# A change to a kernel

A Trainium2 kernel in raw Bass. Each change is traced through the code before it is run; then its result is given, and at the end why.

## The inputs

From the reference program:

~~~python
kernel_name = 'mk_gnn_resnorm_d4_gnn_r64_a272b0'
~~~

The reference program's inputs, by name, type and shape:

~~~text
x: float32 [100000, 48]
src: int32 [50000]
dst: int32 [50000]
edge_attr_48: float32 [50000, 48]
edge_type_8: int32 [50000]
edge_weight: float32 [50000]
edge_weight1: float32 [50000, 1]
L0_gnn_eps: float32 [1]
L2_gnn_weight1: float32 [8, 48, 48]
L2_gnn_weight2: float32 [8, 48, 48]
L2_gnn_bias1: float32 [48]
L2_gnn_bias2: float32 [48]
L3_gnn_theta_w: float32 [48, 48]
L3_gnn_theta_b: float32 [48]
L3_gnn_phi_w: float32 [48, 48]
L3_gnn_phi_b: float32 [48]
~~~

## The kernel

This version passes the check below. Parts that the changes do not touch are left out, as marked.

~~~python
import concourse.bass as bass
from concourse import mybir
from contextlib import ExitStack
F32, I32, F16, BF16 = mybir.dt.float32, mybir.dt.int32, mybir.dt.float16, mybir.dt.bfloat16
ALU, ACT, AX = mybir.AluOpType, mybir.ActivationFunctionType, mybir.AxisListType
N, E, F, R = 100000, 50000, 48, 8
P, T = 128, 4
GE = P * T
U = 4
LU = (4, 4, 2)
NG = -(-E // (GE * U)) * U
NT = NG // U
EP = NG * GE
NC = (NG + 2) * T
RC = R * F // P
# ... lines 16 to 21 stand in the diff
MAIN = HP // 16 * 16
assert HP * LINE == N and ROWS * CHUNKS == LINE and CHUNKS % U == 0
NW = 3 * F + 3
# ... lines 25 to 31 stand in the diff
LW = 52352
LZ = 15 * LW // P
OFF = EP + 1
TW, PW, MW = 4 * F + 1, 2 * F + 1, 2 * F + 3
# ... lines 36 to 40 left out
def wait(eng, sem, value):
    if not isinstance(value, int) or value > 0:
        eng.wait_ge(sem, value)
class Chain:
    def __init__(self, eng, sem, per):
        self.eng, self.sem, self.per = eng, sem, per
    def turn(self, n):
        self.base, self.count = n * self.per, 0
# ... lines 49 to 60 left out
    def sem(self, name):
        self.made.append(self.enter_context(self.nc.semaphore(name)))
        return self.made[-1]
# ... lines 64 to 67 left out
                def _(sp):
                    for s in self.made:
                        sp.sem_clear(s)
# ... lines 71 to 73 left out
def gnn(nc, a, out):
    ctx = ExitStack()
    with ctx:
        def sb(name, shape, dt=F32):
            return ctx.enter_context(nc.sbuf_tensor(name, shape, dt))
        def pair(name, shape, dt=F32):
            return [sb(f"{name}{b}", shape, dt) for b in range(2)]
        def sem(name):
            return ctx.enter_context(nc.semaphore(name))
# ... lines 83 to 89 left out
        lone_rows = edges[0:EP * PW].rearrange("(e w) -> e w", w=PW)
# ... lines 91 to 97 left out
        parent_rows = dram("parent_rows", (EP + 2 * GE, PW))
# ... lines 99 to 101 left out
        lists = dram("lists", (15, LW))
        onehot = dram("onehot", (R + 1, EP))
        onehot_list = dram("onehot_list", (R, EP))
# ... lines 105 to 111 left out
        w1 = sb("w1", [RK, R * F])
# ... lines 113 to 115 left out
        pm = sb("pm", [F, F])
        pmt = sb("pmt", [RK, XL])
        thi = sb("thi", [F + 2, F])
        eps0 = sb("eps0", [P, 1])
        c = sb("c", [P, 1])
        c2 = sb("c2", [P, 1])
        bm = sb("bm", [P, 1])
        lneps = sb("lneps", [P, 1])
        eps100 = sb("eps100", [P, 1])
        zrow = sb("zrow", [1, TW])
        less = sb("less", [1, 1])
        iota1 = sb("iota1", [P, GE])
        far = sb("far", [P, T])
        src = sb("src", [P, NC], I32)
        outf = sb("outf", [P, NC])
        real = sb("real", [P, NC])
        w9 = sb("w9", [P, NC])
# ... lines 133 to 138 stand in the diff
            return table[bass.ds(g * GE + base, GE), :].rearrange("(p t) f -> p (t f)", t=T)
        def cells(table, g, base, c0, c1):
            return table[bass.ds(g * GE + base, GE), c0:c1].rearrange("(p t) f -> p t f", t=T)
# ... lines 142 to 145 left out
        pe_turn, pool_turn, sp_turn = sem("pe_turn"), sem("pool_turn"), sem("sp_turn")
        def slots(name, shape, dt=F32, n=U, scope=ctx):
            return [scope.enter_context(nc.sbuf_tensor(f"{name}{s}", shape, dt)) for s in range(n)]
        ib = slots("ib", [P, 2 * T], I32)
        kb = slots("kb", [MW, GE])
        scan = slots("scan", [MW, GE], n=2)
        cr = slots("cr", [P, T, 3], n=2)
        bank = [ctx.enter_context(nc.psum_tensor(f"bank{b}", [P, GE], F32)) for b in range(8)]
# ... lines 154 to 157 left out
        def loops(u):
            def turns(eng, body, n=NG // u):
                for i in range(2):
                    for s in range(u):
                        body(i, s)
                with eng.Fori(2, n) as i:
                    for s in range(u):
                        body(i, s)
            def turns_of(eng, k):
                return eng.value_load(count[k][0:1, 0:1], min_val=0, max_val=NG // u - 3) + 3
# ... lines 168 to 172 left out
            def part(work, i, s, k, end=None):
                if (end is not None and k <= end) or (end is None and not begun(i, s, k)):
                    return
                work(*back(i, s, k))
            def drained(eng, body, depth, n=NG // u):
                turns(eng, body, n)
                for j in range(depth):
                    body(n + j // u, j % u, j)
            return turns, turns_of, back, begun, part, drained
        turns, turns_of, back, begun, part, drained = loops(U)
        def flat(rows_sb):
            return rows_sb[:, :, :].rearrange("p t f -> p (t f)")
        def to_columns(dst_ps, rows_sb, w=F, c0=0):
            for t in range(T):
                last = nc.tensor.transpose(slot(dst_ps[0:w, :], t), rows_sb[:, t, c0:c0 + w], ident[:, :])
            return last
# ... lines 189 to 236 left out
        with ExitStack() as scope:
# ... lines 238 to 248 left out
            s_kind, s_hot, s_w1, s_pm, s_const, s_col, s_chain, s_ei, s_keep, s_rows, s_ends, s_first, s_carry = (
                sem(n) for n in ("s_kind", "s_hot", "s_w1", "s_pm", "s_const", "s_col", "s_chain", "s_ei", "s_keep",
# ... lines 251 to 255 left out
            with nc.Block() as block:
                @block.sync
                def _(sp):
# ... lines 259 to 264 left out
                    for t, n in consts:
# ... lines 266 to 272 stand in the diff
                    sp.dma_start(pmt[RK - 1:RK, RS:XL], a["below"]).then_inc(s_const, 16)
                    for t, n in wide_consts:
                        sp.dma_start(t[:, :], a[n].partition_broadcast(P)).then_inc(s_const, 16)
# ... lines 276 to 278 left out
                    sp.dma_start(firsts[0][0:1, 0:NG], line_first[0].rearrange("(o g) -> o g", o=1)).then_inc(s_first, 16)
                    sp.wait_ge(s_ends, 2)
                    sp.dma_start(line_first[1].rearrange("(o g) -> o g", o=1), firsts[1][0:1, 1:NG + 1]).then_inc(s_carry, 16)
# ... lines 282 to 286 left out
                    sp.wait_ge(s_hot, 1)
# ... lines 288 to 294 stand in the diff
                    sp.wait_ge(s_first, 32)
                    sp.wait_ge(s_carry, 32)
                @block.gpsimd
                def _(pool):
                    nc.gpsimd.iota(at_i[:, :], pattern=[[1, GE]], base=1, channel_multiplier=GE).then_inc(s_ei, 1)
                    nc.gpsimd.iota(steps_i[:, :], pattern=[[1, LINE]], base=0, channel_multiplier=0).then_inc(s_ei, 1)
                    nc.gpsimd.iota(ei[:, :], pattern=[[GE, NG + 2], [1, T]], base=1, channel_multiplier=T).then_inc(s_ei, 1)
                    nc.gpsimd.iota(one_i[:, :], pattern=[[1, GE]], base=1, channel_multiplier=0).then_inc(s_ei, 1)
                @block.vector
                def _(dve):
                    dc = Chain(dve, s_chain, 38).turn(0)
                    nc.vector.memset(w1[:, :], 0.0)
                    nc.vector.memset(w2[:, :, :], 0.0)
                    nc.vector.memset(pmt[:, :], 0.0).then_inc(s_w1, 1)
# ... lines 309 to 366 left out
                    dve.wait_ge(s_const, 16 * (len(consts) + len(wide_consts) + 6))
# ... lines 368 to 375 left out
                    nc.vector.tensor_tensor(pm[:, :], phi[:, :], theta[:, :], ALU.subtract).then_inc(s_pm, 1)
                    dve.wait_ge(s_carry, 32)
# ... lines 378 to 383 stand in the diff
                nc.gpsimd.indirect_dma_start(
                    out=xdst[:, k * F:(k + 1) * F], out_offset=None, in_=a["x"],
                    in_offset=bass.IndirectOffsetOnAxis(ap=dstc[:, k:k + 1], axis=0)).then_inc(done, 16)
        with Scope(nc) as scope:
# ... lines 388 to 390 left out
            flat_lists = lists.rearrange("k l -> (k l)").rearrange("(q l) -> q l", l=LZ)
# ... lines 392 to 394 left out
            run_end_c = sc("run_end_c", [P, NG * T])
# ... lines 396 to 399 left out
            rest, line_pos, high_pos = sc("rest", [P, NG * T * 5]), sc("line_pos", [HP, LINE]), sc("high_pos", [HP, LINE], BF16)
            s_fixed, s_term = scope.sem("h_fixed"), scope.sem("h_term")
            s_zeros, s_fill, s_list, s_ends, s_endc, s_mark, s_hots, s_count, s_upto, s_below, s_fin, s_turn = (
                scope.sem(f"h_{n}") for n in ("zeros", "fill", "list", "ends", "endc", "mark", "hots", "count", "upto",
                                              "below", "fin", "turn"))
            with nc.Block() as block:
                @block.sync
                def _(sp):
# ... lines 408 to 414 left out
                    sp.dma_start(upper_rows[0:1, :], zrow[:, 0:PW]).then_inc(s_fill, 16)
                    sp.dma_start(edges[EP * PW:(EP + 1) * PW].rearrange("(o w) -> o w", o=1), zrow[:, 0:PW]).then_inc(s_fill, 16)
# ... lines 417 to 421 left out
                    sp.wait_ge(s_list, 64)
# ... lines 423 to 428 stand in the diff
                        g = i * 2 + b
                        wait(act, s_hots, g - 1)
                        nc.scalar.copy(marks[b][:, :], col(line_at, g)).then_inc(s_mark, 1)
# ... lines 432 to 434 left out
                    with act.Fori(2, NG // 2) as i:
# ... lines 436 to 438 left out
                    nc.scalar.copy(fixed[:, 0:NG * T * 5].rearrange("p (c w) -> p c w", w=5)[:, :, 0], run_end_c[:, :]).then_inc(s_fixed, 1)
# ... lines 440 to 502 left out
        with Scope(nc) as scope:
# ... lines 504 to 507 left out
            no, nd, nq = ([sc(f"{n}{b}", [HP, ROWS, F]) for b in range(2)] for n in ("no", "nd", "nq"))
# ... lines 509 to 515 stand in the diff
                scope.sem(f"n_{n}") for n in ("c1", "c2", "q1", "q2", "v1", "v2", "v3", "v4", "s1", "s2", "s3", "s4", "x3", "o",
                                              "pc", "xc", "a1", "a3", "a4", "a6", "a7"))
# ... lines 518 to 522 left out
            with nc.Block() as block:
# ... lines 524 to 534 left out
                    def body(i, s, end=None):
                        part(store, i, s, 1, end)
# ... lines 537 to 542 left out
                def _(act):
# ... lines 544 to 556 left out
                    def keep_x(i, s):
                        act.wait_ge(s_nx[s], 32 * i + 32)
                        wait(act, s_tw[s], 32 * i)
                        nc.scalar.copy(wt[s][:, :, 0:F], nx[s][:, :, :]).then_inc(s_xc, 1)
                    def ends_of(i, s):
                        nc.scalar.copy(wt[s][:, :, NW - 2:NW], node_pos[:, bass.ds((i * U + s) * ROWS, ROWS), :]).then_inc(s_pc, 1)
# ... lines 563 to 571 left out
                        part(lambda *at: square(*at, s_c2, s_q2), i, s, 3, end)
# ... lines 573 to 579 stand in the diff
                def _(dve):
# ... lines 581 to 640 left out
        with Scope(nc) as scope:
            def st(name, w, n=2):
                return slots(name, [P, T, w], n=n, scope=scope)
# ... lines 644 to 653 left out
            psT, psR, psC = bank[0:2], [wide(z, MW) for z in bank[2:4]], bank[4:6]
# ... lines 655 to 686 left out
                    def body(i, s, end=None):
                        part(load, i, s, 0, end)
                        part(store, i, s, 4, end)
                        part(store_list, i, s, 6, end)
# ... lines 691 to 738 left out
                    def body(i, s, end=None):
                        part(relued, i, s, 0, end)
                        part(from_rows, i, s, 1, end)
                        part(run_std, i, s, 1, end)
                        part(unpack, i, s, 3, end)
# ... lines 744 to 781 left out
                    def body(i, s, end=None):
                        part(columns, i, s, 0, end)
                        part(pack_up, i, s, 2, end)
                        part(sums, i, s, 0, end)
# ... lines 786 to 853 left out
        def prepare_moves(q, k, made, key_row, out_row):
            (now, before, after, keep, pen, kind), hot, (total, extra), (s_in, s_total, s_out, s_cnt, s_keep, s_end, s_hot) = made
            q.dma_start(total[:, :], cr[1][P - 1:P, T - 1, 2:3]).then_inc(s_total, 16)
            for tile, o in ((now, 1), (before, 0), (after, 2)):
                q.dma_start(tile[:, :], lines_of(lists[key_row:key_row + 1, o:o + EP])).then_inc(s_in, 16)
            if k == 0:
                q.dma_start(kind[:, :], lines_of(lists[5:6, 1:1 + EP])).then_inc(s_in, 16)
            q.wait_ge(s_keep, 1)
            q.dma_start(lines_of(list_keep[k][0:1, :]), keep[:, :]).then_inc(s_out, 16)
            if k == 0:
                q.dma_start(lines_of(list_keep[k][1:2, :]), pen[:, :]).then_inc(s_out, 16)
                for r in range(R):
                    q.wait_ge(s_hot, r + 2)
                    q.dma_start(lines_of(onehot_list[r:r + 1, :]), hot[r][:, :]).then_inc(s_out, 16)
            q.wait_ge(s_end, 3)
            q.dma_start(lines_of(lists[out_row:out_row + 1, 1:1 + EP]), after[:, :]).then_inc(s_out, 16)
        def prepare_end(q, k, made):
            q.wait_ge(made[3][2], 16 * (2 if k else 3 + R))
        def prepare_lines(dve, k, made):
            (now, before, after, keep, pen, kind), hot, (total, extra), (s_in, s_total, s_out, s_cnt, s_keep, s_end, s_hot) = made
            dve.wait_ge(s_total, 16)
            nc.vector.tensor_scalar(extra[:, :], total[:, :], float(GE * LU[k] - 1 - 3 * GE * LU[k]), 0.0, ALU.add, ALU.max).then_inc(s_cnt, 1)
# ... lines 876 to 882 stand in the diff
            nc.vector.tensor_scalar(pen[:, :], keep[:, :], 1.0, LOW, ALU.subtract, ALU.mult).then_inc(s_keep, 1)
            nc.vector.tensor_tensor(after[:, :], after[:, :], now[:, :], ALU.is_equal).then_inc(s_end, 1)
            if k == 0:
                nc.vector.tensor_scalar(now[:, :], now[:, :], 1.0, None, ALU.subtract).then_inc(s_hot, 1)
                for r in range(R):
# ... lines 888 to 890 left out
            nc.vector.scalar_tensor_tensor(out=after[:, :], in0=after[:, :], scalar=FAR, in1=now[:, :], op0=ALU.mult, op1=ALU.max).then_inc(s_end, 1)
# ... lines 892 to 896 left out
                    def _(sp):
                        prepare_moves(sp, k, made, key_row, out_row)
                        prepare_end(sp, k, made)
                    @block.vector
                    def _(dve):
                        prepare_lines(dve, k, made)
        with Scope(nc) as scope:
            def st(name, w, n=2):
# ... lines 905 to 911 stand in the diff
            xT = slots("bxT", [RK, GE], scope=scope)
            nb, kp = slots("nb", [F, GE], scope=scope), slots("kp", [XL, GE], scope=scope)
            hm = [slots(f"hm{b}", [P, GE], n=RC, scope=scope) for b in range(2)]
            mw, sc, dT = (slots(n, [w, GE], n=2, scope=scope) for n, w in (("mw", F), ("sc", XL), ("dT", RS)))
            big = {k: sets(("by", "bd", "bq"), [P, T, F], k) for k in (2, 3, 4)}
            few = {k: sets(("bm", "bu", "br", "bs"), [P, T], k) for k in (2, 3, 4)}
            psT, psH, psM, psR, psD = bank[0], bank[2:5], bank[5], wide(bank[6], P), bank[7]
            psTh = wide(bank[7], F)
            s_xa, s_ls, s_oh, s_nb, s_kb, s_kp, s_x2w, s_x3w, s_rtw = (
                [scope.sem(f"b_{n}{s}") for s in range(U)] for n in (
                    "xa", "ls", "oh", "nb", "kb", "kp", "x2w", "x3w", "rtw"))
            s_o = [sem(f"b_o{s}") for s in range(U)]
            parent_no, parent = slots("parent_no", [P, T], scope=scope), st("parent", PW, U)
            s_pg = [sem(f"b_pg{s}") for s in range(U)]
            s_pn, s_pw = ([scope.sem(f"b_{n}{s}") for s in range(U)] for n in ("pn", "pw"))
            s_pi = scope.sem("b_pi")
            (s_ones, s_cols, s_xT, s_h, s_h1, s_m, s_mw, s_scan2, s_scan3, s_rows, s_rc, s_rb, s_d, s_dT, s_th,
             s_x2, s_x3, s_xo, s_y4, s_own) = (scope.sem(f"b_{n}") for n in (
                 "ones", "cols", "xT", "h", "h1", "m", "mw", "scan2", "scan3", "rows", "rc", "rb", "d", "dT", "th",
                 "x2", "x3", "xo", "y4", "own"))
# ... lines 932 to 937 stand in the diff
                def _(sp):
                    sp.wait_ge(s_ones, 1)
                    def load(i, s):
                        g = i * U + s
# ... lines 942 to 952 stand in the diff
                        sp.dma_start(kb[s][0:F, :], edge_keep[0:1, bass.ds(g * GE, GE)].to_broadcast([F, GE])).then_inc(s_kb[s], 16)
                        wait(sp, s_scan3, g - U + 1)
                        sp.dma_start(kp[s][RS:XL, :], edge_keep[1:2, bass.ds(g * GE, GE)].to_broadcast([F, GE])).then_inc(s_kp[s], 16)
                    def store_x2(i, s):
                        g = i * U + s
                        sp.wait_ge(s_x2, g + 1)
                        sp.dma_start(rows(layer[2], g, OFF + 1), flat(x2d[s])).then_inc(s_x2w[s], 16)
                    def store_rt(i, s):
# ... lines 961 to 963 left out
                        sp.dma_start(cells(run_rows, g, 1, PW, TW), rt[s][:, :, :]).then_inc(s_rtw[s], 16)
                    def store_x3(i, s):
                        g = i * U + s
# ... lines 967 to 996 stand in the diff
                    def square(k, i, s):
# ... lines 998 to 1004 left out
                    def copy_x(i, s):
# ... lines 1006 to 1012 stand in the diff
                        wait(act, s_th, g - 1)
                        nc.scalar.copy(dT[b][0:F, :], psD[0:F, :]).then_inc(s_dT, 1)
                    def hidden(i, s):
                        g, b = i * U + s, s % 2
                        wait(act, s_m, g - 1)
                        for q in range(RC):
                            act.wait_ge(s_h, RC * g + q + 1)
                            nc.scalar.activation(hm[b][q][:, :], psH[q][:, :], ACT.Relu, bias=bias1[:, q:q + 1]).then_inc(s_h1, 1)
                    def copy_rows(i, s):
# ... lines 1022 to 1024 left out
                        wait(act, s_rtw[s], 16 * i)
                        nc.scalar.copy(rt[s][:, :, F:2 * F], psR[:, :, RS:XL]).then_inc(s_rc, 1)
                    def number(i, s):
# ... lines 1028 to 1036 stand in the diff
                        part(hidden, i, s, 0, end)
# ... lines 1038 to 1040 left out
                        part(lambda *at: root(4, *at), i, s, 3, end)
# ... lines 1042 to 1048 stand in the diff
                    bound = pool.to_reg(N - 1)
                    def scatter(i, s):
# ... lines 1051 to 1057 left out
                    def fetch(i, s):
                        pool.wait_ge(s_pi, i * U + s + 1)
                        wait(pool, s_pw[s], 16 * i)
# ... lines 1061 to 1080 stand in the diff
                        wait(pe, s_mw, g)
                        wait(pe, s_scan3, g)
                        pe.sem_inc(pe_turn, 1)
                        nc.tensor.matmul(psM[0:XL, :], pmt[:, :], xT[s][:, :], start=True, stop=False)
                        for q in range(RC):
                            last = nc.tensor.matmul(psM[0:XL, :], w2[:, q, :], hm[b][q][:, :], start=False, stop=q == RC - 1)
# ... lines 1087 to 1093 left out
                    def first(i, s):
                        g = i * U + s
                        pe.wait_ge(s_xT, g + 1)
                        pe.wait_ge(s_oh[s], (i + 1) * 16)
# ... lines 1098 to 1108 left out
                    def sums(i, s):
# ... lines 1110 to 1114 left out
                        to_rows(psR, sc[b], XL).then_inc(s_rows, 1)
                    def body(i, s, end=None):
                        part(columns, i, s, 0, end)
                        part(second, i, s, 1, end)
                        part(cols_d, i, s, 3, end)
                        part(first, i, s, 0, end)
                        part(own, i, s, 3, end)
                        part(sums, i, s, 1, end)
                    pe.wait_ge(s_ones, 1)
                    drained(pe, body, 3)
                @block.vector
# ... lines 1126 to 1133 stand in the diff
                    last.then_inc(s_ones, 1)
                    prepare_lines(dve, 0, first_list)
# ... lines 1136 to 1237 left out
                    def _(sp):
                        for z in tables:
                            sp.dma_start(z[0:1, :], zrow[:, 0:z.shape[1]]).then_inc(s_row, 16)
                        sp.wait_ge(s_row, 16 * len(tables))
                    @block.vector
                    def _(dve):
                        for z in clear:
                            nc.vector.memset(z[:, :], 0)
        def level(k, table):
# ... lines 1247 to 1251 left out
            turns, turns_of, back, begun, part, drained = loops(U)
            with Scope(nc) as scope:
                def st(name, w, n=2):
                    return slots(f"l{k}_{name}", [P, T, w], n=n, scope=scope)
# ... lines 1256 to 1271 left out
                psT, psR, psC = bank[0:2], [wide(z, wm) for z in bank[2:4]], bank[4:6]
# ... lines 1273 to 1277 left out
                with nc.Block() as block:
# ... lines 1279 to 1390 left out
                    def _(pool):
                        n = turns_of(pool, k)
                        bound = pool.to_reg(EP)
                        def fetch(i, s):
# ... lines 1395 to 1403 left out
                        def scatter(i, s):
# ... lines 1405 to 1412 left out
                        def body(i, s, end=None):
                            part(fetch, i, s, 0, end)
                            if k == 1:
                                part(scatter, i, s, late, end)
# ... lines 1417 to 1442 left out
                        def body(i, s, end=None):
                            part(columns, i, s, 0, end)
                            if k < 2:
                                part(pack_up, i, s, packs, end)
                            part(sums, i, s, 0, end)
# ... lines 1448 to 1497 left out
                        def body(i, s, end=None):
                            part(message, i, s, 0, end)
                            part(run_end, i, s, 1, end)
                            part(add_up, i, s, 0, end)
# ... lines 1502 to 1511 left out
        def steps(runs):
            U = LU[2]
            turns, turns_of, back, begun, part, drained = loops(U)
            with Scope(nc) as scope:
                def st(name, n=2):
                    return slots(name, [P, T, F], n=n, scope=scope)
# ... lines 1518 to 1525 left out
                s_stage, s_msg, s_cols, s_scan, s_rows, s_rb, s_acc, s_obs = (
                    se(n) for n in ("stage", "msg", "cols", "scan", "rows", "rb", "acc", "obs"))
                psT, psR = bank[0:2], [wide(z, F) for z in bank[2:4]]
                with nc.Block() as block:
# ... lines 1530 to 1542 left out
                            def body(i, s, end=None):
                                part(load, i, s, 0, end)
                                part(store, i, s, 2, end)
# ... lines 1546 to 1552 left out
                    def _(act):
                        n = turns_of(act, 2)
                        m = n * U
                        def one(k, source, target, mode):
# ... lines 1557 to 1559 left out
                            def number(i, s):
                                nc.scalar.copy(ob[s][:, :], col(oi2, i * U + s)).then_inc(s_obs, 1)
# ... lines 1562 to 1568 left out
                            def body(i, s):
                                stage(i + (s + 2) // U, (s + 2) % U)
                                if mode == "end":
                                    wait(act, s_o[s], i * 16 * T)
                                    number(i, s)
                                if mode != "first":
                                    unload(i, s)
# ... lines 1576 to 1581 left out
                    def _(pool):
# ... lines 1583 to 1585 left out
                        def one(k, source, target, mode):
                            def fetch(i, s):
                                g = i * U + s
                                wait(pool, s_msg, k * m + g - U + 1)
                                pool.wait_ge(s_stage, k * (m + 2) + g + 1)
                                pool.sem_inc(pool_turn, 1)
                                for ins in gather(s, source, gb, F):
                                    ins.then_inc(s_g[s], 16)
                            def scatter(i, s):
# ... lines 1595 to 1602 left out
                            def body(i, s, end=None):
                                part(fetch, i, s, 0, end)
                                if mode == "end":
                                    part(scatter, i, s, 2, end)
# ... lines 1607 to 1667 left out
                            def body(i, s, end=None):
                                part(message, i, s, 0, end)
                                part(epilogue, i, s, 1, end)
                                part(add_up, i, s, 0, end)
# ... lines 1672 to 1696 left out
        with Scope(nc) as scope:
# ... lines 1698 to 1703 left out
            with nc.Block() as block:
# ... lines 1705 to 1717 left out
                    def body(i, s, end=None):
                        part(load, i, s, 0, end)
                        part(store, i, s, 3, end)
# ... lines 1721 to 1735 left out
                    def body(i, s, end=None):
                        part(root, i, s, 1, end)
                        part(square, i, s, 0, end)
                    drained(act, body, 1, n)
                @block.vector
                def _(dve):
# ... lines 1742 to 1758 left out
                    def scaled(i, s):
# ... lines 1760 to 1763 left out
                        ln.count = 1
                        ln.then(nc.vector.reciprocal(r[:, :], std[:, :]))
                        nc.vector.tensor_tensor(xd(g), d[:, :, :], mid(r[:, :], T), ALU.mult).then_inc(s_xd, 1)
                    def body(i, s, end=None):
                        part(square_sum, i, s, 1, end)
                        part(scaled, i, s, 1, end)
                        part(add, i, s, 0, end)
                    drained(dve, body, 1, n)
# ... lines 1772 to 1778 stand in the diff
            big, few = norm_tiles(scope, "cn", 0)
            psT, psR, psH, psM = bank[0:2], [wide(z, F) for z in bank[2:4]], bank[4:7], bank[7]
            s_kb, s_oh, s_nb, s_sg = ([scope.sem(f"c_{n}{s}") for s in range(U)] for n in ("kb", "oh", "nb", "sg"))
            s_g = [sem(f"c_g{s}") for s in range(U)]
            s_x3 = [scope.sem(f"c_x3{b}") for b in range(2)]
            (s_gap, s_stage, s_cols, s_xT, s_h, s_h1, s_m, s_mw, s_scan, s_rows, s_sum, s_epi, s_xd, s_var, s_std) = (
                scope.sem(f"c_{n}") for n in ("gap", "stage", "cols", "xT", "h", "h1", "m", "mw", "scan", "rows",
                                              "sum", "epi", "xd", "var", "std"))
            with nc.Block() as block:
                @block.sync
                def _(sp):
                    n = turns_of(sp, 0)
                    sp.wait_ge(s_gap, 1)
# ... lines 1792 to 1798 stand in the diff
                        sp.dma_start(kb[s][0:F, :], list_keep[0][0:1, bass.ds(g * GE, GE)].to_broadcast([F, GE])).then_inc(s_kb[s], 16)
                        wait(sp, s_sum, g - U + 1)
                        sp.dma_start(sg[s][:, :, :], cells(held, g, 0, 0, F)).then_inc(s_sg[s], 16)
                    def store(i, s):
                        g = i * U + s
                        sp.wait_ge(s_xd, g + 1)
                        sp.dma_start(rows(layer[3], g, 1), XD[:, bass.ds(g * T * F, T * F)]).then_inc(s_x3[s % 2], 16)
                    def body(i, s, end=None):
                        part(load, i, s, 0, end)
                        part(store, i, s, 3, end)
                    drained(sp, body, 3, n)
                    for b in range(2):
                        sp.wait_ge(s_x3[b], 32 * n)
                    sp.sem_inc(sp_turn, 1)
# ... lines 1813 to 1831 left out
                    def body(i, s, end=None):
                        if end is None:
                            stage(i + (s + 2) // U, (s + 2) % U)
                        part(hidden, i, s, 0, end)
                        part(root, i, s, 2, end)
# ... lines 1837 to 1841 left out
                def _(pool):
                    n = turns_of(pool, 0)
                    def body(i, s):
                        g = i * U + s
                        wait(pool, s_cols, g - U + 1)
                        pool.wait_ge(s_stage, g + 1)
                        pool.sem_inc(pool_turn, 1)
                        for ins in gather(s, layer[2], gb, F):
                            ins.then_inc(s_g[s], 16)
                    turns(pool, body, n)
                @block.tensor
                def _(pe):
# ... lines 1854 to 1868 left out
                    def columns(i, s):
                        g = i * U + s
                        pe.wait_ge(s_g[s], (i + 1) * 16 * T)
                        wait(pe, s_xT, g - 1)
                        pe.sem_inc(pe_turn, 1)
                        to_columns(psT[s % 2], gb[s]).then_inc(s_cols, 1)
                    def first(i, s):
                        g = i * U + s
                        pe.wait_ge(s_xT, g + 1)
                        pe.wait_ge(s_oh[s], (i + 1) * 16)
# ... lines 1879 to 1885 stand in the diff
                        part(sums, i, s, 2, end)
                        part(first, i, s, 0, end)
                    drained(pe, body, 2, n)
                @block.vector
                def _(dve):
                    n = turns_of(dve, 0)
# ... lines 1892 to 1898 stand in the diff
                        y = big[0]
# ... lines 1900 to 1922 left out
                    def body(i, s, end=None):
                        part(weigh, i, s, 1, end)
                        part(add_up, i, s, 1, end)
                        part(epilogue, i, s, 2, end)
                    drained(dve, body, 2, n)
        with Scope(nc) as scope:
            gb, sg = (slots(n, [P, T, F], scope=scope) for n in ("dgb", "dsg"))
            lc = slots("doc", [P, T], scope=scope)
            dT, xT = slots("ddT", [RS, GE], n=2, scope=scope), slots("xT3", [F, GE], n=2, scope=scope)
# ... lines 1932 to 1934 left out
            psT, psR, psM, psD = bank[0:2], [wide(z, F) for z in bank[2:4]], bank[4], bank[5][0:F, :]
# ... lines 1936 to 1941 left out
            with nc.Block() as block:
# ... lines 1943 to 1956 left out
                def _(act):
# ... lines 1958 to 1977 left out
                    def number(i, s):
                        act.wait_ge(s_lc[s], (i + 1) * 16)
                        wait(act, s_o[s], i * 16 * T)
                        nc.scalar.copy(ob[s][:, :], lc[s][:, :]).then_inc(s_obs, 1)
                    def body(i, s, end=None):
                        if end is None:
                            stage(i + (s + 2) // U, (s + 2) % U)
                        part(own, i, s, 0, end)
                        part(copies, i, s, 0, end)
                        part(number, i, s, 2, end)
                        part(root, i, s, 2, end)
# ... lines 1989 to 1993 left out
                def _(pool):
                    n = turns_of(pool, 0)
                    bound = pool.to_reg(N - 1)
                    def fetch(i, s):
                        g = i * U + s
                        wait(pool, s_cols, g - U + 1)
                        pool.wait_ge(s_stage, g + 1)
                        pool.sem_inc(pool_turn, 1)
                        for ins in gather(s, layer[3], gb, F):
                            ins.then_inc(s_g[s], 16)
                    def scatter(i, s):
# ... lines 2005 to 2012 left out
                    def body(i, s, end=None):
                        part(fetch, i, s, 0, end)
                        part(scatter, i, s, 3, end)
# ... lines 2016 to 2047 left out
                    def body(i, s, end=None):
                        part(columns, i, s, 0, end)
                        part(total, i, s, 1, end)
                        part(message, i, s, 0, end)
# ... lines 2052 to 2081 left out
                    def body(i, s, end=None):
                        part(epilogue, i, s, 2, end)
                        part(add_up, i, s, 0, end)
# ... lines 2085 to 2128 left out
~~~

## The check

Each version is built for the chip and then run in the instruction-level simulator with its race detector on. The run must end, and the outputs must be finite and agree with the reference within bounds. A version can fail by a data race, a semaphore race, a deadlock, NaN or inf, wrong values, a read of memory that it has not written, or a refusal by the build. The simulator fills memory that was never written with NaN and refuses most reads of bytes that still belong to an earlier tile.

## Change 1, to the kernel above

~~~diff
--- before.py
+++ after.py
@@ -16,6 +16,7 @@
 XW = F + 1
 HP = 125
 LINE = N // HP
+EARLY = 32
 HALF = LINE // 2
 ROWS = 20
 CHUNKS = LINE // ROWS
@@ -25,7 +26,8 @@
 K3 = 3
 RS = 64
 XL = RS + F
-RK = XL + R + 1
+XB = 2 * F
+RK = XB + R + 1
 ZW = 1920
 FILL = EP * F // P // NT
 assert FILL * NT * P == EP * F
@@ -133,6 +135,7 @@
         fixed3 = sb("fixed3", [P, K3, NG * T * 5], BF16)
         iota_h = sb("iota_h", [P, GE], F16)
         count = [sb(f"count{k}", [1, 1], I32) for k in range(3)]
+        count_b = sb("count_b", [1, 1], I32)
         def col(ap, g):
             return ap[:, bass.ds(g * T, T)]
         def rows(table, g, base=0):
@@ -266,7 +269,7 @@
                         sp.dma_start(t[:], a[n]).then_inc(s_const, 16)
                     sp.wait_ge(s_w1, 1)
                     sp.dma_start(w1[0:F, :], a["w1"]).then_inc(s_const, 16)
-                    sp.dma_start(w1[XL:RK, :], a["apart"]).then_inc(s_const, 16)
+                    sp.dma_start(w1[XB:RK, :], a["apart"]).then_inc(s_const, 16)
                     sp.dma_start(w2[:, :, 0:F], a["w2"]).then_inc(s_const, 16)
                     sp.dma_start(thi[F:F + 1, :], a["theta_b"].partition_broadcast(1)).then_inc(s_const, 16)
                     sp.dma_start(thi[F + 1:F + 2, :], a["phi_b"].partition_broadcast(1)).then_inc(s_const, 16)
@@ -288,7 +291,7 @@
                     for r in range(R):
                         sp.dma_start(onehot[r:r + 1, :].rearrange("o (g e) -> (o g) e", e=GE), hot[r][:, :]).then_inc(s_rows, 16)
                     sp.wait_ge(s_pm, 1)
-                    sp.dma_start(pmt[RS:XL, RS:XL], pm[:, :]).then_inc(s_pm, 16)
+                    sp.dma_start(pmt[F:XB, RS:XL], pm[:, :]).then_inc(s_pm, 16)
                     sp.wait_ge(s_rows, 16 * (2 + R))
                     sp.wait_ge(s_const, 16 * (len(consts) + len(wide_consts) + 6))
                     sp.wait_ge(s_pm, 17)
@@ -378,6 +381,7 @@
                     dc.then(nc.vector.tensor_scalar(ends[0][:, 0:GE], ends[1][:, 0:GE], carry[:, 0:1], None, ALU.min))
                     dve.wait_ge(s_pm, 1)
                     dc.last()
+        s_late = sem("n_late")
         def fetch_dst(g, done):
             for t in range(T):
                 k = g * T + t
@@ -423,6 +427,10 @@
                     for r in (3, 8, 12):
                         sp.dma_start(lists[r:r + 1, 0:1], less[:, :]).then_inc(s_fill, 16)
                     sp.wait_ge(s_fill, 16 * (2 + 3 + 2 + 3))
+                @block.gpsimd
+                def _(pool):
+                    for g in range(EARLY):
+                        fetch_dst(g, s_late)
                 @block.scalar
                 def _(act):
                     def mark(i, b):
@@ -509,7 +517,6 @@
             nm, ns1, ns2, ns3, ns4, nr1, nr2, nr3, nr4, nu1, nu2, nv2, nu3, nu4, nv4 = (
                 sc(n, [HP, ROWS]) for n in ("nm", "ns1", "ns2", "ns3", "ns4", "nr1", "nr2", "nr3", "nr4", "nu1", "nu2", "nv2",
                                             "nu3", "nu4", "nv4"))
-            s_late = sem("n_late")
             s_nx, s_tw = ([scope.sem(f"n_{n}{s}") for s in range(U)] for n in ("nx", "tw"))
             s_ow = [scope.sem(f"n_ow{b}") for b in range(2)]
             (s_c1, s_c2, s_q1, s_q2, s_v1, s_v2, s_v3, s_v4, s_s1, s_s2, s_s3, s_s4, s_x3, s_o, s_pc, s_xc, s_a1, s_a3, s_a4, s_a6, s_a7) = (
@@ -573,7 +580,7 @@
                     drained(act, body, 4, turns_n)
                 @block.gpsimd
                 def _(pool):
-                    for g in range(NG):
+                    for g in range(EARLY, NG):
                         fetch_dst(g, s_late)
                     pool.wait_ge(s_late, NG * 16 * T)
                 @block.vector
@@ -876,7 +883,10 @@
             dve.wait_ge(s_cnt, 1)
             nc.vector.tensor_copy(count[k][:, :], extra[:, :]).then_inc(s_cnt, 1)
             dve.wait_ge(s_cnt, 2)
-            nc.vector.tensor_scalar(count[k][:, :], count[k][:, :], (GE * LU[k]).bit_length() - 1, None, ALU.logical_shift_right)
+            nc.vector.tensor_scalar(count[k][:, :], count[k][:, :], (GE * LU[k]).bit_length() - 1, None, ALU.logical_shift_right).then_inc(s_cnt, 1)
+            if k == 0:
+                dve.wait_ge(s_cnt, 3)
+                nc.vector.tensor_scalar(count_b[:, :], count[k][:, :], NT - 4, None, ALU.min).then_inc(s_cnt, 1)
             dve.wait_ge(s_in, 16 * (4 if k == 0 else 3))
             nc.vector.tensor_tensor(keep[:, :], now[:, :], before[:, :], ALU.is_equal).then_inc(s_end, 1)
             dve.wait_ge(s_end, 1)
@@ -905,7 +915,7 @@
                 return slots(name, [P, T, w], n=n, scope=scope)
             def sets(names, shape, k):
                 return [scope.enter_context(nc.sbuf_tensor(f"{n}{k}_", shape, F32)) for n in names]
-            xa, ls, rt = st("xa", PW, U), st("lsb", XL, U), st("rt", 2 * F, U)
+            xa, ls, rt = st("xa", PW, U), st("lsb", PW, U), st("rt", 2 * F, U)
             x2d, x3d, xo = st("x2d", F, U), st("x3d", F, U), st("xob", F, U)
             ob = slots("ob", [P, T], I32, scope=scope)
             own_row = slots("own_row", [P, T], scope=scope)
@@ -932,6 +942,24 @@
             zeros = scope.enter_context(nc.sbuf_tensor("bzeros", [P, FILL], F32))
             s_fill = scope.sem("b_fill")
             first_list = preparation(0, scope)
+            s_count = first_list[3][3]
+            def listed(eng, body, after, depth):
+                for i in range(2):
+                    for s in range(U):
+                        body(i, s, listed=True)
+                eng.wait_ge(s_count, 4)
+                m = eng.value_load(count_b[0:1, 0:1], min_val=0, max_val=NT - 4) + 3
+                with eng.Fori(2, m) as i:
+                    for s in range(U):
+                        body(i, s, listed=True)
+                after(m)
+                with eng.Fori(m, NT) as i:
+                    for s in range(U):
+                        body(i, s)
+                for j in range(depth):
+                    body(NT + j // U, j % U, j)
+            def part_of(i):
+                return i - 1 if not isinstance(i, int) or i > 0 else NT - 1
             s_cen, s_sq, s_var, s_std, s_ln = ({k: scope.sem(f"b_{n}{k}") for k in (2, 3, 4)} for n in ("cen", "sq", "var", "std", "ln"))
             with nc.Block() as block:
                 @block.sync
@@ -942,11 +970,10 @@
                         wait(sp, s_own, g - U + 1)
                         sp.dma_start(xa[s][:, :, :], cells(upper_rows, g, 1, 0, PW)).then_inc(s_xa[s], 16)
                         wait(sp, s_cols, g - U + 1)
-                        sp.dma_start(ls[s][:, :, 0:F], cells(lone_rows, g, 0, 0, F)).then_inc(s_ls[s], 16)
-                        sp.dma_start(ls[s][:, :, RS:XL], cells(lone_rows, g, 0, F, 2 * F)).then_inc(s_ls[s], 16)
+                        sp.dma_start(ls[s][:, :, :], cells(lone_rows, g, 0, 0, PW)).then_inc(s_ls[s], 16)
                         wait(sp, s_m, g - U + 1)
                         sp.sem_inc(sp_turn, 1)
-                        sp.dma_start(xT[s][XL:RK, :], onehot[:, bass.ds(g * GE, GE)]).then_inc(s_oh[s], 16)
+                        sp.dma_start(xT[s][XB:RK, :], onehot[:, bass.ds(g * GE, GE)]).then_inc(s_oh[s], 16)
                         wait(sp, s_mw, g - U + 1)
                         sp.dma_start(nb[s][:, :], a["norm_row"][bass.ds(g * GE, GE)].partition_broadcast(F)).then_inc(s_nb[s], 16)
                         wait(sp, s_scan2, g - U + 1)
@@ -967,30 +994,42 @@
                         sp.wait_ge(s_x3, g + 1)
                         sp.dma_start(rows(layer[3], g, OFF + 1), flat(x3d[s])).then_inc(s_x3w[s], 16)
                     def load_numbers(i, s):
-                        g = i * U + s
-                        wait(sp, s_pi, g - U + 1)
+                        wait(sp, s_pi, i * U + s - U + 1)
                         sp.sem_inc(sp_turn, 1)
-                        sp.dma_start(parent_no[s][:, :], lists[0:1, bass.ds(g * GE + 1, GE)].rearrange("o (p t) -> (o p) t", t=T)).then_inc(s_pn[s], 16)
+                        sp.dma_start(parent_no[s][:, :], lists[0:1, bass.ds((part_of(i) * U + s) * GE + 1, GE)].rearrange("o (p t) -> (o p) t", t=T)).then_inc(s_pn[s], 16)
                     def store_parents(i, s):
-                        g = i * U + s
                         sp.wait_ge(s_pg[s], (i + 1) * 16 * T)
                         sp.sem_inc(sp_turn, 1)
-                        sp.dma_start(rows(parent_rows, g), flat(parent[s])).then_inc(s_pw[s], 16)
+                        sp.dma_start(rows(parent_rows, part_of(i) * U + s), flat(parent[s])).then_inc(s_pw[s], 16)
+                    def rest_of_parents(m):
+                        for s in range(U):
+                            store_parents(m, s)
+                            sp.wait_ge(s_pw[s], (m + 1) * 16)
+                        sp.sem_inc(sp_turn, 1)
+                        past = turns_of(sp, 0)
+                        for s in range(2):
+                            sp.dma_start(rows(parent_rows, past * U + s), flat(parent[s])).then_inc(s_pw[s], 16)
+                            sp.wait_ge(s_pw[s], (m + 2) * 16)
+                        sp.sem_inc(sp_turn, 1)
                     def clear(i, s):
                         z = (*deep_sum, *layer.values())[s]
                         sp.dma_start(z[0:EP, :].rearrange("(p r) f -> p (r f)", p=P)[:, bass.ds(i * FILL, FILL)], zeros[:, :]).then_inc(s_fill, 16)
-                    def body(i, s, end=None):
+                    def body(i, s, end=None, listed=False):
                         part(load, i, s, 0, end)
-                        part(load_numbers, i, s, 0, end)
+                        if listed:
+                            load_numbers(i + 1, s)
                         part(clear, i, s, 0, end)
-                        part(store_x2, i, s, 2, end)
-                        part(store_rt, i, s, 3, end)
-                        part(store_x3, i, s, 4, end)
-                        part(store_parents, i, s, 5, end)
-                    drained(sp, body, 5)
+                        part(store_x2, i, s, 3, end)
+                        part(store_rt, i, s, 4, end)
+                        part(store_x3, i, s, 5, end)
+                        if listed:
+                            store_parents(i, s)
+                    for s in range(U):
+                        load_numbers(0, s)
+                    listed(sp, body, rest_of_parents, 5)
                     sp.wait_ge(s_fill, 16 * NG)
                     for s in range(U):
-                        for done in (s_x2w, s_rtw, s_x3w, s_pw):
+                        for done in (s_x2w, s_rtw, s_x3w):
                             sp.wait_ge(done[s], 16 * NT)
                 @block.scalar
                 def _(act):
@@ -1006,7 +1045,7 @@
                         g = i * U + s
                         act.wait_ge(s_cols, g + 1)
                         wait(act, s_m, g - U + 1)
-                        nc.scalar.copy(xT[s][0:XL, :], psT[0:XL, :]).then_inc(s_xT, 1)
+                        nc.scalar.copy(xT[s][0:XB, :], psT[0:XB, :]).then_inc(s_xT, 1)
                     def copy_d(i, s):
                         g, b = i * U + s, s % 2
                         act.wait_ge(s_d, g + 1)
@@ -1028,9 +1067,10 @@
                         act.wait_ge(s_pn[s], (i + 1) * 16)
                         wait(act, s_pg[s], i * 16 * T)
                         nc.scalar.copy(ib[s][:, 0:T], parent_no[s][:, :]).then_inc(s_pi, 1)
-                    def body(i, s, end=None):
+                    def body(i, s, end=None, listed=False):
                         part(copy_x, i, s, 0, end)
-                        part(number, i, s, 1, end)
+                        if listed:
+                            number(i + 1, s)
                         part(lambda *at: square(2, *at), i, s, 0, end)
                         part(copy_d, i, s, 3, end)
                         part(lambda *at: root(2, *at), i, s, 0, end)
@@ -1042,7 +1082,9 @@
                         part(copy_rows, i, s, 1, end)
                     prepare_moves(act, 0, first_list, 3, 6)
                     act.wait_ge(s_ones, 1)
-                    drained(act, body, 3)
+                    for s in range(U):
+                        number(0, s)
+                    listed(act, body, lambda m: None, 3)
                     prepare_end(act, 0, first_list)
                 @block.gpsimd
                 def _(pool):
@@ -1061,20 +1103,23 @@
                         pool.sem_inc(pool_turn, 1)
                         for ins in gather(s, upper_rows, parent, PW):
                             ins.then_inc(s_pg[s], 16)
-                    def body(i, s):
-                        fetch(i, s)
-                        scatter(i, s)
-                    turns(pool, body)
+                    def body(i, s, end=None, listed=False):
+                        if listed:
+                            fetch(i + 1, s)
+                        part(scatter, i, s, 3, end)
+                    for s in range(U):
+                        fetch(0, s)
+                    listed(pool, body, lambda m: None, 3)
                     for s in range(U):
                         pool.wait_ge(s_o[s], NT * 16 * T)
                 @block.tensor
                 def _(pe):
                     def columns(i, s):
                         g = i * U + s
-                        pe.wait_ge(s_ls[s], (i + 1) * 32)
+                        pe.wait_ge(s_ls[s], (i + 1) * 16)
                         wait(pe, s_xT, g)
                         pe.sem_inc(pe_turn, 1)
-                        to_columns(psT, ls[s], XL).then_inc(s_cols, 1)
+                        to_columns(psT, ls[s], XB).then_inc(s_cols, 1)
                     def second(i, s):
                         g, b = i * U + s, s % 2
                         pe.wait_ge(s_h1, RC * (g + 1))
@@ -1126,8 +1171,6 @@
                 def _(dve):
                     ln = {k: Chain(dve, s_ln[k], n) for k, n in ((2, 3), (3, 3), (4, 2))}
                     nc.vector.memset(zeros[:, :], 0.0)
-                    for z in ls:
-                        nc.vector.memset(z[:, :, F:RS], 0.0)
                     for b in range(2):
                         nc.vector.memset(sc[b][32:RS, :], 1.0)
                         last = nc.vector.memset(dT[b][32:RS, :], 1.0)
@@ -1772,7 +1815,7 @@
         with Scope(nc) as scope:
             gb = slots("cgb", [P, T, F], scope=scope)
             sg = slots("csg", [P, T, F], scope=scope)
-            xT = slots("xT", [XL + R, GE], scope=scope)
+            xT = slots("xT", [XB + R, GE], scope=scope)
             hm = [slots(f"chm{b}", [P, GE], n=RC, scope=scope) for b in range(2)]
             mw = slots("cmw", [F, GE], n=2, scope=scope)
             nb = slots("cnb", [F, GE], scope=scope)
@@ -1792,7 +1835,7 @@
                     def load(i, s):
                         g = i * U + s
                         wait(sp, s_h, RC * (g - U + 1))
-                        sp.dma_start(xT[s][XL:XL + R, :], onehot_list[:, bass.ds(g * GE, GE)]).then_inc(s_oh[s], 16)
+                        sp.dma_start(xT[s][XB:XB + R, :], onehot_list[:, bass.ds(g * GE, GE)]).then_inc(s_oh[s], 16)
                         wait(sp, s_mw, g - U + 1)
                         sp.dma_start(nb[s][:, :], lists[4:5, bass.ds(g * GE + 1, GE)].to_broadcast([F, GE])).then_inc(s_nb[s], 16)
                         wait(sp, s_scan, g - U + 1)
@@ -1879,7 +1922,7 @@
                         pe.sem_inc(pe_turn, 1)
                         for q in range(RC):
                             wait(pe, s_h1, RC * (g - 1) + q + 1)
-                            nc.tensor.matmul(psH[q][:, :], w1[0:XL + R, q * P:(q + 1) * P], xT[s][:, :], start=True, stop=True).then_inc(s_h, 1)
+                            nc.tensor.matmul(psH[q][:, :], w1[0:XB + R, q * P:(q + 1) * P], xT[s][:, :], start=True, stop=True).then_inc(s_h, 1)
                     def body(i, s, end=None):
                         part(columns, i, s, 0, end)
                         part(second, i, s, 1, end)
@@ -1892,7 +1935,7 @@
                     epi = Chain(dve, s_epi, 5)
                     for x in xT:
                         nc.vector.memset(x[32:RS, :], 0.0)
-                        last = nc.vector.memset(x[RS:XL, :], 0.0)
+                        last = nc.vector.memset(x[RS:XB, :], 0.0)
                     last.then_inc(s_gap, 1)
                     def epilogue(i, s):
                         g = i * U + s
~~~

### Trace

1. Hunks in order.
- `EARLY = 32`.
- `XB = 96`; `RK` goes from 121 to 105.
- New `count_b` [1,1] I32.
- `w1[XB:RK]` takes `apart`; `pmt[F:XB, RS:XL]` takes `pm`.
- `s_late` moves before the h scope. Pool fetches groups 0..31 in the h block and 32..99 in the n block.
- `prepare_lines`: the shift increments `s_cnt`; for k=0 a `min` writes `count_b`.
- `ls` becomes [P,T,97]; new helpers `listed` and `part_of`.
- SP: one `ls` load, onehot into `xT[96:105]`, numbers one turn ahead, parents stored only while listed, `rest_of_parents`, store lags 3/4/5, end waits on `s_pw` gone.
- ACT copies 96 rows; `number(i + 1, s)`.
- Pool fetches ahead and scatters at lag 3.
- PE waits 16 per `ls` turn and transposes 96 columns; the memset of the `ls` gap is gone.
- C scope: `xT` of 104 rows, `w1[0:104]`, memset `x[RS:XB]`.

2. Constants: NG=100, NT=25, EP=51200, GE=512, F=48, PW=97, R=8, RC=3. RK−XB = 9 is the row count of `onehot` (R+1), as RK−XL was before.

3. Feature layout. `ls` is filled by one DMA of columns 0..96 of `lone_rows`, whose width is PW=97. `to_columns(psT, ls[s], XB)` reads columns 0..95, all written. ACT writes `xT[0:96]` from `psT[0:96]`, and the DMA writes rows 96..104, so all 105 rows are written. Is the removed memset missed? It covered columns 48..63, now data. `last` is still bound by the `dT` memset, so `s_ones` still gets its increment. Closed.

4. Weights. `w1` is zeroed, then rows 0..47 and 96..104 are loaded; rows 48..95 stay zero against finite data. `pmt[48:96, 64:112]` is 48 by 48 like `pm`, and faces the second half, now in rows 48..95. Row RK−1=104 still takes `below` and meets the last onehot row. `psM[0:XL]` has K=105 on both operands. The DMA counts on `s_const` do not change. `s_ls` rises by 16 a turn and PE waits `(i + 1) * 16`: one DMA per slot and turn, so full counts agree.

5. C scope. Memsets cover 32..63 and 64..95, the ACT copy covers the first F rows, and the DMA covers 96..103. K is 104 in `w1[0:XB + R]`, rows 96..103 being the first eight of `apart`. The start partitions 32 and 64 span 32 rows each. Closed.

6. Early fetch. Pool issues 32·4=128 indirect DMAs on `s_late`, then 272 more; 400·16=6400 equals `NG * 16 * T`. The only printed wait asks for the full total, so mixed completions cannot fool it. `s_late` comes from `sem`, not `scope.sem`, so the h scope's `sem_clear` does not touch its count. Are `xdst` and `dstc` live in the h scope? Their declarations are left out. `fetch_dst` stands outside both scopes, and the n block started its fetches with no wait. That fits persistent buffers filled earlier, but the writer of `dstc` cannot be seen. This stays a risk, with no printed conflict.

7. Counts. DVE raises `s_cnt` to 1, 2, then 3 by the shift; the `min` waits for 3 and raises it to 4. `first_list[3][3]` is `s_cnt` in the tuple. SP, ACT and Pool each wait for 4 before `value_load`. The skill page on VectorE says that the DRAIN does not make a same-engine read after write safe and that a semaphore removes the stale read, and `dve.wait_ge(s_cnt, 3)` gives it. `turns_of(sp, 0)` reads `count[0]`, also covered by 4. For k=1 and 2 the sum stops at 3 and no printed line waits above 2.

8. Loop bounds. m = min(count,21)+3 lies in 3..24, so `Fori(2, m)` and `Fori(m, NT)` each have a trip. Turn 0 handles part 24 and turn j handles part j−1. With m=24, turns 0..24 cover 24,0..23: all 25. With count=5, n=8 and m=8: parts 0..7 plus 24. So every part below n is stored.

9. Past rows. With n=25, `past`=25 writes groups 100 and 101, ending at 102·512=52224=EP+2·GE, the exact size. With n=24 it writes over groups 96 and 97, which turn 0 stored. Is that ordered? `rest_of_parents` waits every `s_pw[s]` for (m+1)·16 first, so yes. Readers of `parent_rows` are in left-out lines; two groups past the end match the two-ahead staging shape in the printed stages.

10. Is `parent[s]` written before its first store now that turn 0 uses part 24? The old loop gathered part 24 as well, but last. If a gather skipped rows there, the first store would read bytes that the gather had not written. The h scope has `flat_lists` and `s_zeros`, and `upper_rows[0]` is loaded from `zrow`; an unused number of 0 would point at that row. The fill lines are left out. Nothing printed gives `lists[0]` a far value, so no failure is shown.

11. Slots, by hand for s=0. Prelude: SP loads number turn 0, ACT waits `s_pn`≥16 and raises `s_pi`, Pool gathers and `s_pg[0]` reaches 64. SP body 0: `load_numbers(1,0)` waits `s_pi`≥1, then `store_parents(0,0)` waits `s_pg`≥64. ACT `number(1,0)` waits `s_pn`≥32 and `s_pg`≥64, so `ib` is free. Pool `fetch(1,0)` waits `s_pi`≥5 and `s_pw`≥16, so `parent[0]` is free. Trip i=7: `s_pi`≥29, then `s_pg`≥512. Last: m=24 waits 25·64=1600 and `s_pw` for 400; SP adds 16 for slots 0 and 1 and waits 416. The removed final wait is thus replaced.

12. Cycle? SP body g needs `number` from ACT body g−4 and the gather from Pool body g−4. That Pool body follows the scatter of group g−8, whose work can use loads through g−5. SP issues `load_numbers` before the lagged stores, so ACT body g can proceed when `store_x2(g-3)` waits. `load(g)` waits `s_own` for group g−4; slot reuse there needs the x2, rt and x3 stores of g−8, issued by bodies g−5, g−4 and g−3. With x3 that is before g. A scatter of h−4 sits in Pool body h−1, which needs SP body h−1 and ACT body h−1, both before any reuse of slot h. No cycle found.

13. Drains. SP depth 5 covers lag 5 and Pool depth 3 covers lag 3: groups 97..99 are scattered at j=0..2. `s_o` still reaches NT·16·T per slot. `clear` runs all 25 turns, giving 16·NG. PE and DVE keep the full NT turns, as do the unlisted bodies of the others.

14. Weighing. No printed line gives a certain fault. The riskiest new access is the reordered `parent[s]` gather and its partial store; its hand-offs are closed by `wait(pool, s_pw[s], 16 * i)` and `sp.wait_ge(s_pg[s], (i + 1) * 16 * T)`. Among the things that rest on unseen lines are whether `dstc` is ready in the h scope, which past rows of `parent_rows` are read, and what turn 0's gather of part 24 reads. The forecast is a pass.

Verdict before the run: it passes the check (chance of passing: 77 in 100).

### Result

The version passed the check. It also gave the right result on a Trainium2 chip.

## Why change 1 passed

A near version produced NaN or inf:

~~~text
NonfiniteError: parent_rows has 49664 nan elements, 100%
~~~

From that version to this one:

~~~diff
--- before.py
+++ after.py
@@ -1006,4 +1006,10 @@
                             store_parents(m, s)
                             sp.wait_ge(s_pw[s], (m + 1) * 16)
+                        sp.sem_inc(sp_turn, 1)
+                        past = turns_of(sp, 0)
+                        for s in range(2):
+                            sp.dma_start(rows(parent_rows, past * U + s), flat(parent[s])).then_inc(s_pw[s], 16)
+                            sp.wait_ge(s_pw[s], (m + 2) * 16)
+                        sp.sem_inc(sp_turn, 1)
                     def clear(i, s):
                         z = (*deep_sum, *layer.values())[s]
~~~

The riskiest point is which groups of `parent_rows` exist once parents are gathered only for listed turns. Turns 0 to m cover part 24 and parts 0 to m−1. With m below 24, group m·4 and the next one would stay unwritten. Before the change, `drained(sp, body, 5)` stored all 25 parts, groups 0 to 99, whatever the count was; for a listed count below 25 turns that protected any read just past the end.

The near version lacks the block after the `(m + 1) * 16` wait. Its message counts 49664 NaN elements, 100%, which is 512·97: one whole group of `parent_rows` never written. A later stage therefore reads at least one group that no listed turn stores. The reader is in left-out lines. Likely it is a load-ahead at n·4 or n·4+1, as in the printed `stage(i + (s + 2) // U, (s + 2) % U)`, which runs two groups ahead.

`sp.dma_start(rows(parent_rows, past * U + s), flat(parent[s]))` writes exactly those two groups from slots that hold gathered rows. The wait for `(m + 1) * 16` puts them after every earlier parent store, and `(m + 2) * 16` makes them land. The deciding rule, that in the simulator a float read of never-written DRAM finds NaN, comes from the check and the message. The passing version was also right on the chip; no chip run of the near version is shown.

The trace in hindsight. The forecast was right. Steps 8 and 9 decided it: the first counts the stored parts, the second finds that the added stores fill groups n·4 and n·4+1 and fit in 52224 rows. Step 9 tied the two groups to a two-ahead shape but did not say that leaving them out gives NaN, and step 14 ranked the `parent[s]` hand-off as the riskiest access instead, keeping the past rows only as an open doubt. Steps 6, 9 and 10 rested on left-out lines. The result settles them for this input: `dstc` is ready for the early fetches, the past rows read are covered, and turn 0's gather of part 24 gives no NaN.

To carry over. When a loop that filled a whole table is cut to a runtime count, check how far past that count later load-ahead stages read, and that those rows are still written before the reads.
